# A change to a kernel

A Trainium2 kernel in raw Bass. Each change is traced through the code before it is run; then its result is given, and at the end why.

## The inputs

From the reference program:

~~~python
kernel_name = 'mk_seq_postln_d2_jaxref_r8_5dfd17'
~~~

The reference program's inputs, by name, type and shape:

~~~text
L0_attn_x: float32 [2, 1024, 128]
L0_attn_basis_q: float32 [32, 128]
L0_attn_phase_q: float32 [128, 32]
L0_attn_amp_q: float32 [128, 32]
L0_attn_basis_k: float32 [32, 128]
L0_attn_phase_k: float32 [128, 32]
L0_attn_amp_k: float32 [128, 32]
L0_attn_basis_v: float32 [32, 128]
L0_attn_phase_v: float32 [128, 32]
L0_attn_amp_v: float32 [128, 32]
L0_attn_basis_o: float32 [32, 128]
L0_attn_phase_o: float32 [128, 32]
L0_attn_amp_o: float32 [128, 32]
L0_ffn_router_w: float32 [128, 8]
L0_ffn_w1: float32 [8, 128, 512]
L0_ffn_b1: float32 [8, 512]
L0_ffn_w2: float32 [8, 512, 128]
L0_ffn_b2: float32 [8, 128]
L0_ffn_sw1: float32 [128, 512]
L0_ffn_sb1: float32 [512]
L0_ffn_sw2: float32 [512, 128]
L0_ffn_sb2: float32 [128]
L1_attn_W_in: float32 [128, 512]
L1_attn_conv_w: float32 [256, 1, 4]
L1_attn_conv_b: float32 [256]
L1_attn_W_x: float32 [256, 40]
L1_attn_W_dt: float32 [8, 256]
L1_attn_b_dt: float32 [256]
L1_attn_A_log: float32 [256, 16]
L1_attn_D: float32 [256]
L1_attn_W_out: float32 [256, 128]
L1_ffn_cn_w1: float32 [128, 128]
L1_ffn_cn_b1: float32 [128]
L1_ffn_cn_w2: float32 [128, 64]
L1_ffn_cn_b2: float32 [64]
L1_ffn_cn_w3: float32 [64, 32]
L1_ffn_cn_b3: float32 [32]
L1_ffn_cn_w4: float32 [32, 1]
L1_ffn_cn_b4: float32 [1]
L1_ffn_gc_w1: float32 [128, 64]
L1_ffn_gc_b1: float32 [64]
L1_ffn_gc_w2: float32 [64, 32]
L1_ffn_gc_b2: float32 [32]
L1_ffn_gc_w3: float32 [32, 1]
L1_ffn_gc_b3: float32 [1]
L1_ffn_adaptive_range: float32 [1]
~~~

## The kernel

This version passes the check below. Parts that the changes do not touch are left out, as marked.

~~~python
from contextlib import ExitStack
import concourse.bass as bass
from concourse import mybir
F32 = mybir.dt.float32
BF16 = mybir.dt.bfloat16
I32 = mybir.dt.int32
ALU = mybir.AluOpType
ACT = mybir.ActivationFunctionType
AX = mybir.AxisListType.X
P = 128
B, L, C = 2, 1024, 128
NTOK = B * L
NT = NTOK // P
CH = 512
NCH = NTOK // CH
HEADS, HD, HARM = 16, 8, 32
UNITS = B * HEADS
ROWS = 9 * HD
TOP = 8 * HD
UNIT_LOADED, TWIN_LOADED = 6 * 16, 4 * 16
ALL_UNITS = UNITS // 4 * UNIT_LOADED
KT = L // P
SCALE = HD ** -0.5
EPS = 1e-5
TWO_PI = 6.283185307179586
PI_HI = 6.28125
PI_MID = 0.0019350051879882812
PI_LO = TWO_PI - PI_HI - PI_MID
ROUND = 12582912.0
EXP, FF, CAP = 8, 512, 640
FT, ST = FF // P, CAP // P
SLOTS = EXP * CAP
SHARED_SCALE = 0.1
EXP_FLOOR = -87.3
GATE_EPS = 1.1920929e-07
DIN, ST_N, TAPS, RANK = 256, 16, 4, 8
DT = DIN // P
SCANS = B * DT * ST_N
HRING = 4
LOG_RATE_MAX = 80.0
CYCLES = 3
NET_LOADS = 22
NET_STEPS = 6
ARENA = 33 * 1024
B1_ROW, SB1_ROW, CONVB_ROW, BDT_ROW, D_ROW, CNB1_ROW, BROWS = 0, 32, 36, 38, 40, 42, 43
NPROB = 4
ITEMS, T_AT = 17, 4
MAXT_READ = 16 + T_AT + 1
LAST_READ = 16 + ITEMS + ITEMS * (UNITS - 2) + 1
class Chain:
    def __init__(self, eng, sem):
        self.eng, self.sem, self.n = eng, sem, 0
    def __call__(self, ins):
        self.mark(ins)
        self.wait()
    def mark(self, ins):
        ins.then_inc(self.sem, 1)
        self.n += 1
        return ins
    def wait(self):
        self.eng.wait_ge(self.sem, self.n)
def build(nc, a, out):
    ctx = ExitStack()
    with ctx:
        def sb(name, shape, dt=F32):
            return ctx.enter_context(nc.sbuf_tensor(name, shape, dt))
        def sem(name):
            return ctx.enter_context(nc.semaphore(name))
        def dram(name, shape, dt=F32):
            return nc.dram_tensor(name, shape, dt, kind="Internal").ap()
        pair = [ctx.enter_context(nc.psum_tensor(f"pair{i}", [P, 2 * CH], F32)) for i in range(4)]
        bank = [pair[i // 2][:, (i % 2) * CH:(i % 2 + 1) * CH] for i in range(8)]
# ... lines 73 to 82 left out
        ident = sb("ident", [P, P])
        ident_b = sb("ident_b", [P, P], BF16)
        xnum = sb("xnum", [P, NT, C + 1])
        xres = xnum[:, :, 0:C]
# ... lines 87 to 94 left out
        AR = sb("arena", [P, ARENA])
        used = [0]
        def ar(nfloat):
            at = used[0]
            used[0] += nfloat
            assert used[0] <= ARENA, used[0]
            return AR[:, at:at + nfloat]
# ... lines 102 to 138 left out
        before = sb("before", [P, P], BF16)
# ... lines 140 to 144 left out
        R = {n: sb("r_" + n, [P, EXP, NT]) for n in ("lg", "ls", "ex", "gates", "t1", "t2")}
        RW = {n: sb("rw_" + n, [P, 2, EXP, NT]) for n in ("mask", "incl", "pos", "keep", "t")}
# ... lines 147 to 185 left out
        U_PAIR, GATE_PAIR, DELTA_PAIR, BC_PAIR = (0, 1, 0, 3), (2, 3, 2, 2), (0, 3, 2, 0), (1, 1)
# ... lines 187 to 192 left out
        wout = sb("wout", [P, DT, C])
        sel = sb("sel", [96, 2 * ST_N, P], BF16)
        cw1, cw2, cw3, cw4 = (sb(f"cw{j + 1}", [P, n]) for j, n in enumerate((P, P // 2, P // 4, 1)))
        cb2, cb3, cb4 = sb("cb2", [P, 1]), sb("cb3", [P, 1]), sb("cb4", [P, 1])
        gw = [sb(f"gw{j}", sh) for j, sh in ((1, [P, 64]), (2, [64, 32]), (3, [32, 1]))]
        gb1, gb2, gb3 = sb("gb1", [64, 1]), sb("gb2", [32, 1]), sb("gb3", [P, 1])
        w4b, gw3b = sb("w4b", [P, P]), sb("gw3b", [32, P])
        rng = sb("rng", [P, 1])
        sgn = sb("sgn", [P, 1])
        gmean = sb("gmean", [P, 2, B])
        g1, g2, gf = sb("g1", [64, B]), sb("g2", [32, B]), sb("gf", [P, B])
        c_in = sb("c_in", [P, 4, B])
        ln_stats = sb("ln_stats", [P, NT, 6])
        lnv = sb("lnv", [P, NT, 2])
        def one(tile, g):
            return tile[:, bass.ds(g, 1), :].rearrange("p o n -> p (o n)")
        S = {}
        def s_(name):
            if name not in S:
                S[name] = sem(name)
            return S[name]
        def ln_start(dve, v, ch, t0, n):
            for t in range(t0, t0 + n):
                ch.mark(v.bn_stats(ln_stats[:, t, :], xres[:, t, :]))
            ch.wait()
            for t in range(t0, t0 + n):
                ch.mark(v.bn_aggr(lnv[:, t, :], ln_stats[:, t, :]))
            ch.wait()
            v.tensor_scalar(lnv[:, t0:t0 + n, 1], lnv[:, t0:t0 + n, 1], EPS, None, ALU.add).then_inc(s_("ln_var"), 1)
        def ln_end(dve, v, ch, t0, n, count, ready):
            dve.wait_ge(s_("ln_sqrt"), count)
            ch(v.reciprocal(lnv[:, t0:t0 + n, 1], lnv[:, t0:t0 + n, 1]))
            for t in range(t0, t0 + n):
                last = v.tensor_scalar(xres[:, t, :], xres[:, t, :], lnv[:, t, 0:1], lnv[:, t, 1:2], ALU.subtract, ALU.mult)
                last.then_inc(s_(ready), 1)
        block = ctx.enter_context(nc.Block())
        @block.sync
        def _(sp):
# ... lines 231 to 256 left out
            def column(t):
                return t.rearrange("(p o) -> p o", o=1)
            def everywhere(t):
                return bass.AP(tensor=t.tensor, offset=0, ap=[[0, P], [1, 1]])
            for dst, src in [(cw1[:, :], a[f + "cn_w1"]), (cw2[:, :], a[f + "cn_w2"])] + \
# ... lines 262 to 264 left out
                    [(cb3[32 * j:32 * j + 32, :], column(a[f + "cn_b3"])) for j in range(4)] + \
                    [(gw[j][:, :], a[f + f"gc_w{j + 1}"]) for j in range(3)] + \
                    [(gb1[:, :], column(a[f + "gc_b1"])), (gb2[:, :], column(a[f + "gc_b2"])),
                     (cb4[:, :], everywhere(a[f + "cn_b4"])), (gb3[:, :], everywhere(a[f + "gc_b3"])),
                     (rng[:, :], everywhere(a[f + "adaptive_range"]))]:
                sp.dma_start(dst, src).then_inc(s_("net_loaded"), 16)
# ... lines 271 to 292 left out
            def load_max(count, slot, m):
                sp.wait_ge(s_("ring_read"), count)
                sp.dma_start(qbuf[96:99, slot, :], mT[0:24, m, :]).then_inc(s_(f"max_loaded{slot}"), 16)
            def load_heads(u, n, loaded):
                row, b = (u % HEADS) * HD, u // HEADS
                for par in range(2):
                    src = bass.AP(tensor=head_out_d.tensor, offset=(u * 2 + par) * (HD + 1) * L,
                                  ap=[[2 * (HD + 1) * L, n], [L, HD], [1, L]])
                    sp.dma_start(o_par[row:row + n * HD, par, b * L:(b + 1) * L], src).then_inc(s_(loaded), 16)
            def load_dens(b, loaded):
                for par in range(2):
                    src = bass.AP(tensor=head_out_d.tensor, offset=((b * HEADS * 2 + par) * (HD + 1) + HD) * L,
                                  ap=[[L // 4, 4], [2 * (HD + 1) * L, HEADS], [1, L // 4]])
                    sp.dma_start(den[64 * b:64 * b + 64, par, :], src).then_inc(s_(loaded), 16)
# ... lines 307 to 353 left out
            def load_weights(e, s):
                sp.dma_start(w1r[:, s, :], bass.AP(tensor=a["L0_ffn_w1"].tensor, offset=e * C * FF, ap=[[FF, C], [1, FF]]))\
                    .then_inc(s_(f"expert_loaded{s}"), 16)
                sp.dma_start(w2r[:, s, :, :], bass.AP(tensor=a["L0_ffn_w2"].tensor, offset=e * FF * C,
                                                      ap=[[C, P], [P * C, FT], [1, C]])).then_inc(s_(f"expert_loaded{s}"), 16)
            def load_slots(e, s):
                sp.dma_start(xer[:, s, :, :], bass.AP(tensor=slot_x_d.tensor, offset=e * CAP * (C + 1),
                                                      ap=[[C + 1, P], [P * (C + 1), ST], [1, C + 1]]))\
                    .then_inc(s_(f"slots_loaded{s}"), 16)
# ... lines 363 to 368 left out
            def expert_io(i, s):
                e = 2 * i + s
                sp.wait_ge(s_("xeT_done"), e + 1)
                sp.wait_ge(s_("number_kept"), e + 1)
                load_slots(e + 2, s)
                sp.wait_ge(s_("ye_ready"), e + 2)
                load_weights(e + 2, s)
# ... lines 376 to 395 left out
            def twist(i, h):
                sp.wait_ge(s_("state_ready"), NCH * i + 2 * h + 2)
                for dst, src in ((0, 64), (64, 0)):
                    sp.dma_start(tw_in[dst:dst + 64, 2 * h:2 * h + 2, :].rearrange("p c n -> p (c n)"),
                                 xT[src:src + 64, h * L:(h + 1) * L]).then_inc(s_(f"loaded{h}"), 16)
# ... lines 401 to 409 left out
        def _(pool):
# ... lines 411 to 422 left out
            pool.wait_ge(s_("qk_cleared"), 1)
            ch(g.memset(ident_b[:], 0.0))
            ch(g.affine_select(out=ident_b[:], in_=ident_b[:], compare_op=ALU.not_equal, fill=1.0, base=0,
                               pattern=[[-1, P]], channel_multiplier=1))
            ch.mark(g.memset(neg1[:, :], -1.0))
            ch(g.memset(vst[:, :, :, :], 0.0))
            ch(g.memset(vst[:, :, :, HD:HD + 1], 1.0))
            def stage_v(u, s):
                src = vtok[:, :, :, :, :].rearrange("p b h k d -> p (b h) k d")
                return g.tensor_copy(vst[:, s, :, 0:HD], src[:, bass.ds(u, 1), :, :].rearrange("p o k d -> p (o k) d"))
# ... lines 433 to 454 left out
                def __init__(self, start):
                    self.start, self.n = start, 0
                def __call__(self, ins):
                    ins.then_inc(s_("pool_chain"), 1)
                    self.n += 1
                    pool.wait_ge(s_("pool_chain"), self.start + self.n)
# ... lines 461 to 483 left out
            split_max(0, 0, ch)
            ch(g.memset(sel[:], 0.0))
            split_max(1, 1, ch)
            def clear_sel(q):
                ch(g.affine_select(out=sel[:], in_=sel[:], compare_op=ALU.not_equal, fill=1.0, base=-32 * q,
                                   pattern=[[-1, 2 * ST_N], [0, P]], channel_multiplier=1))
            def make_expand():
# ... lines 491 to 533 left out
            def scatter_y(s, k):
                g.indirect_dma_start(out=picked_d[:, :],
                                     out_offset=bass.IndirectOffsetOnAxis(ap=back_i[:, s, k:k + 1], axis=0),
                                     in_=yer[:, s, k, :], in_offset=None).then_inc(s_(f"ye_stored{s}"), 16)
# ... lines 538 to 569 left out
            def finish_delta(q):
                g.tensor_tensor(delta[:, q, :], delta[:, q, :], sp_l[:, q, :], ALU.add).then_inc(s_("later_terms"), 1)
            def finish_du(q):
                pool.wait_ge(s_("later_terms"), 2 * q - 1)
                g.tensor_tensor(du[:, q, :], delta[:, q, :], uu[:, q, :], ALU.mult).then_inc(s_("later_terms"), 1)
# ... lines 575 to 591 left out
        def _(act):
# ... lines 593 to 625 left out
            def exps(G, kt, w):
                act.wait_ge(s_("st_done"), G + 2)
                act.wait_ge(s_("probs_free"), G + 1)
                sc.activation(probs[:, kt % NPROB, :], st_pair[kt % 2][:, :], ACT.Exp, scale=SCALE)\
                    .then_inc(s_("exp_done"), 1)
# ... lines 631 to 641 left out
                sc.copy(pvs[:, s % 2, :], pv_bank).then_inc(s_("pv_copied"), 1)
                if last and s == 3:
                    act.wait_ge(s_("pv_copied"), UNITS + 1)
                    for qh in range(2):
                        dst = bass.AP(tensor=head_out_d.tensor, offset=(u * 2 + 1) * (HD + 1) * L + qh * CH,
                                      ap=[[L, HD + 1], [1, CH]])
                        act.dma_start(dst, pvs[64 + 32 * qh:64 + 32 * qh + HD + 1, 1, :]).then_inc(s_("head_stored1"), 16)
            with act.Fori(0, UNITS // 4 - 1) as i:
                for s in range(4):
                    unit(i, s, False)
            for s in range(4):
                unit(UNITS // 4 - 1, s, True)
            for b in range(B):
                for gi in (2 * b, 2 * b + 1):
                    act.wait_ge(s_("ln_var"), gi + 1)
                    sc.activation(lnv[:, 4 * gi:4 * gi + 4, 1], lnv[:, 4 * gi:4 * gi + 4, 1], ACT.Sqrt).then_inc(s_("ln_sqrt"), 1)
                for c in (2 * b, 2 * b + 1):
                    act.wait_ge(s_("xT_done"), 1 * NCH + c + 1)
                    sc.copy(xT[:, c * CH:(c + 1) * CH], bank[c][:, :]).then_inc(s_("x_turned"), 1)
            act.wait_ge(s_("biasT_ready"), 1)
            act.wait_ge(s_("logits_shifted"), 1)
            sc.activation(R["ex"][:, :, :], R["ls"][:, :, :], ACT.Exp).then_inc(s_("gate_exp"), 1)
            for c in range(NCH):
                if c >= 2:
                    act.wait_ge(s_("shared_done"), c - 1)
                for f in range(FT):
                    act.wait_ge(s_("shared_up"), c * FT + f + 1)
                    sc.activation(hsT[:, c % 2, f, :], bank[f][:, :], ACT.Silu, bias=biasT[:, SB1_ROW + f:SB1_ROW + f + 1])\
                        .then_inc(s_("shared_act"), 1)
            def expert_act(i, s):
                e = 2 * i + s
                act.wait_ge(s_("ye_done"), e + 1)
                for f in range(FT):
                    act.wait_ge(s_("up_done"), FT * e + f + 1)
                    sc.activation(hT[:, f, :].rearrange("p (h n) -> p h n", h=2),
                                  pair[1 + f % 2][:, :].rearrange("p (h n) -> p h n", h=2)[:, :, 0:CAP // 2],
                                  ACT.Silu, bias=biasT[:, bass.ds(FT * e + f, 1)]).then_inc(s_("up_act"), 1)
            with act.Fori(0, EXP // 2) as i:
                for s in range(2):
                    expert_act(i, s)
            act.wait_ge(s_("mask_ready"), 3)
            for gi in range(1, 4):
                act.wait_ge(s_(f"picked{gi}"), 2 * 16)
                for tt in range(4 * gi, 4 * gi + 4):
                    ins = sc.activation(picked[:, 0, tt, :], picked[:, 0, tt, :], ACT.Identity, scale=rt2[:, 4, 0, tt:tt + 1])
                ins.then_inc(s_("first_scaled"), 1)
            def copy_x2T(c):
                act.wait_ge(s_("xT_done"), 2 * NCH + c + 1)
                sc.copy(xT[:, c * CH:(c + 1) * CH], bank[c][:, :]).then_inc(s_("x_turned"), 1)
            for gi in range(4):
                act.wait_ge(s_("ln_var"), 4 + gi + 1)
                sc.activation(lnv[:, 4 * gi:4 * gi + 4, 1], lnv[:, 4 * gi:4 * gi + 4, 1], ACT.Sqrt).then_inc(s_("ln_sqrt"), 1)
                if gi >= 2:
                    copy_x2T(gi - 2)
            def last_tap(q):
                d = q % DT
                act.wait_ge(s_("u_in_done"), q + 1)
                sc.activation(uu[:, q, :], pair[U_PAIR[q]][:, :], ACT.Identity, bias=biasT[:, CONVB_ROW + d:CONVB_ROW + d + 1],
                              scale=convw[:, d, TAPS - 1:TAPS]).then_inc(s_("last_tap"), 1)
            def silu_gate(q):
                act.wait_ge(s_("gate_done"), q + 1)
                sc.activation(gate[:, q, :], pair[GATE_PAIR[q]][:, :], ACT.Silu).then_inc(s_("gate_ready"), 1)
            def silu_u(q):
                act.wait_ge(s_("taps_done"), q + 1)
                sc.activation(uu[:, q, :], uu[:, q, :], ACT.Silu).then_inc(s_("u_ready"), 1)
            def bc_part1(b):
                act.wait_ge(s_("bc_done"), b + 1)
                sl, src = slice(b * L, (b + 1) * L), pair[BC_PAIR[b]]
                sc.copy(low[96:96 + RANK, sl], src[96:96 + RANK, :]).then_inc(s_("low_ready"), 1)
                sc.copy(b_rows[0:ST_N, sl], src[0:ST_N, :]).then_inc(s_("bc_1"), 1)
                sc.copy(bc_parts[0:96, sl], src[0:96, :]).then_inc(s_("bc_1"), 1)
            def bc_part2(b):
                act.wait_ge(s_("bc_rest"), b + 1)
                sl = slice(b * L, (b + 1) * L)
                sc.copy(bc_p2[0:96, sl], bc_r[0:96, sl]).then_inc(s_("bc_2"), 1)
            def exp_abs(q):
                act.wait_ge(s_("delta_done"), q + 1)
                bias = biasT[:, BDT_ROW + q % 2:BDT_ROW + q % 2 + 1]
                sc.activation(sp_l[:, q, :], pair[DELTA_PAIR[q]][:, :], ACT.Abs, bias=bias).then_inc(s_("sp_abs"), 1)
                act.wait_ge(s_("sp_abs"), q + 1)
                sc.activation(du[:, q, :], sp_l[:, q, :], ACT.Exp, scale=-1.0).then_inc(s_("sp_exp"), 1)
            last_tap(0)
            copy_x2T(2)
            copy_x2T(3)
            silu_gate(0)
            last_tap(1)
            silu_u(0)
            silu_gate(1)
            last_tap(2)
            silu_gate(2)
            silu_u(1)
            last_tap(3)
            silu_u(2)
            bc_part1(0)
            silu_gate(3)
            silu_u(3)
            bc_part2(0)
            act.wait_ge(s_("rate_step"), 1)
            sc.activation(alog[:, :, :], alog[:, :, :], ACT.Exp).then_inc(s_("rate_step"), 1)
            exp_abs(0)
            bc_part1(1)
            exp_abs(1)
            exp_abs(2)
            bc_part2(1)
            exp_abs(3)
            for q in range(B * DT):
                act.wait_ge(s_("sp_exp"), q + 1)
                act.wait_ge(s_("sp_w_ready"), q + 1)
                sc.activation(sp_l[:, q, :], sp_w[:, q, :], ACT.Ln).then_inc(s_("sp_ln"), 1)
            act.wait_ge(s_("rate_step"), 3)
            act.wait_ge(s_("sp_relu"), B * DT)
            for k in range(SCANS):
                q, n = k // ST_N, k % ST_N
                if q == 0 and n == 0:
                    act.wait_ge(s_("first_terms"), 1)
                if q > 0 and n == 0:
                    act.wait_ge(s_("later_terms"), 2 * q - 1)
                if k >= 2:
                    act.wait_ge(s_("h_ready"), k - 1)
                sc.activation(dA_pair[k % 2][:, :], delta[:, q, :], ACT.Exp, scale=alog[:, q % DT, n:n + 1])\
                    .then_inc(s_("dA_ready"), 1)
            def copy_x3T(c):
                act.wait_ge(s_("xT_done"), 3 * NCH + c + 1)
                sc.copy(xT[:, c * CH:(c + 1) * CH], bank[c][:, :]).then_inc(s_("state_ready"), 1)
            for gi in range(4):
                act.wait_ge(s_("ln_var"), 8 + gi + 1)
                sc.activation(lnv[:, 4 * gi:4 * gi + 4, 1], lnv[:, 4 * gi:4 * gi + 4, 1], ACT.Sqrt).then_inc(s_("ln_sqrt"), 1)
                if gi >= 2:
                    copy_x3T(gi - 2)
            copy_x3T(2)
            copy_x3T(3)
            act.wait_ge(s_("net_loaded"), NET_LOADS * 16)
            def global_act(n, dst, src, function, bias, scale=1.0):
                act.wait_ge(s_("global_mm"), n + 1)
                sc.activation(dst, src, function, bias=bias, scale=scale).then_inc(s_("global_act"), 1)
            def gelu1(i, h, k):
                act.wait_ge(s_(f"net_mm{h}"), NET_STEPS * i + k + 1)
                sc.activation(m1[:, 2 * h + k, :], bank[2 * h + k][:, :], ACT.Gelu, bias=biasT[:, CNB1_ROW:CNB1_ROW + 1])\
                    .then_inc(s_(f"net_act{h}"), 1)
            def gelu2(i, h):
                act.wait_ge(s_(f"net_mm{h}"), NET_STEPS * i + 3)
                sc.activation(m2[:, h, :], bank[4 + h][:, :], ACT.Gelu, bias=cb2[:, :]).then_inc(s_(f"net_act{h}"), 1)
            def gelu3(i, h):
                rows = slice(64 * h, 64 * h + 64)
                act.wait_ge(s_(f"net_mm{h}"), NET_STEPS * i + 4)
                sc.activation(m3[rows, :], bank[6][rows, :], ACT.Gelu, bias=cb3[rows, :]).then_inc(s_(f"net_act{h}"), 1)
            def tanh(i, h):
                for k in range(2):
                    act.wait_ge(s_(f"net_mm{h}"), NET_STEPS * i + 4 + k + 1)
                    act.wait_ge(s_("state_ready"), NCH * i + 2 * h + 2)
                    sc.activation(tf[:, 2 * h + k, :], bank[2 * h + k][:, :], ACT.Tanh, bias=cb4[:, :], scale=0.5)\
                        .then_inc(s_(f"net_act{h}"), 1)
            gelu1(0, 0, 0)
            gelu1(0, 0, 1)
            act.wait_ge(s_("mean_ready"), 1)
            global_act(0, g1[:, :], bank[7][0:64, 0:B], ACT.Gelu, gb1[:, :])
            gelu2(0, 0)
            global_act(1, g2[:, :], bank[7][0:32, 0:B], ACT.Gelu, gb2[:, :])
            gelu3(0, 0)
            global_act(2, gf[:, :], bank[7][:, 0:B], ACT.Tanh, gb3[:, :], 0.5)
            for i in range(CYCLES):
                if i > 0:
                    gelu3(i, 0)
                gelu1(i, 1, 0)
                gelu1(i, 1, 1)
                tanh(i, 0)
                gelu2(i, 1)
                if i + 1 < CYCLES:
                    gelu1(i + 1, 0, 0)
                gelu3(i, 1)
                if i + 1 < CYCLES:
                    gelu1(i + 1, 0, 1)
                    gelu2(i + 1, 0)
                tanh(i, 1)
            for gi in range(4):
                act.wait_ge(s_("ln_var"), 12 + gi + 1)
                sc.activation(lnv[:, 4 * gi:4 * gi + 4, 1], lnv[:, 4 * gi:4 * gi + 4, 1], ACT.Sqrt).then_inc(s_("ln_sqrt"), 1)
        @block.vector
        def _(dve):
            v = nc.vector
            ch = Chain(dve, s_("dve_chain"))
            dve.wait_ge(s_("phase_loaded"), 4 * 16)
            ph = wph[:, :, :].rearrange("p j h -> p (j h)")
            ch(v.tensor_scalar(wtmp[:, 1, :], ph, 1.0 / TWO_PI, 0.25, ALU.mult, ALU.add))
            ch(v.tensor_scalar(wtmp[:, 0, :], wtmp[:, 1, :], ROUND, None, ALU.add))
            ch(v.tensor_scalar(wtmp[:, 1, :], wtmp[:, 0, :], ROUND, None, ALU.subtract))
            ch(v.scalar_tensor_tensor(wtmp[:, 0, :], wtmp[:, 1, :], -PI_HI, ph, ALU.mult, ALU.add))
            ch(v.scalar_tensor_tensor(wtmp[:, 2, :], wtmp[:, 1, :], -PI_MID, wtmp[:, 0, :], ALU.mult, ALU.add))
            ch(v.scalar_tensor_tensor(wtmp[:, 0, :], wtmp[:, 1, :], -PI_LO, wtmp[:, 2, :], ALU.mult, ALU.add))
            ch(v.tensor_scalar(wtmp[:, 2, :], wtmp[:, 0, :], TWO_PI / 4, 3.1415925, ALU.add, ALU.min))
            v.tensor_scalar(wtmp[:, 0, :], wtmp[:, 2, :], -3.1415925, None, ALU.max).then_inc(s_("args_ready"), 1)
            for c in range(1, NCH, 2):
                dve.wait_ge(s_("xT_done"), c + 1)
                v.tensor_copy(xT[:, c * CH:(c + 1) * CH], bank[c][:, :]).then_inc(s_("xT_copied_v"), 1)
            dve.wait_ge(s_("sin_done"), 1)
            dve.wait_ge(s_("amp_loaded"), 4 * 16)
            v.tensor_tensor(wtmp[:, 2, :], wtmp[:, 1, :], wam[:, :, :].rearrange("p j h -> p (j h)"), ALU.mult)\
                .then_inc(s_("wcos_ready"), 1)
            dve.wait_ge(s_("wcosT_done"), 1)
            v.tensor_copy(wcosT[:], bank[4][:, 0:P]).then_inc(s_("wcos_ready"), 1)
            dve.wait_ge(s_("weff_done"), 1)
            for j in range(4):
                v.tensor_copy(weff[:, j, :], bank[4 + j][:, 256:256 + C]).then_inc(s_("weff_copied"), 1)
            dve.wait_ge(s_("weff_done"), 2)
            v.tensor_copy(biasT[:, :], bank[5][:, 0:BROWS]).then_inc(s_("biasT_ready"), 1)
            n = 0
            for b in range(B):
                for w, split in ((0, q_split), (1, k_split)):
                    for c in (2 * b, 2 * b + 1):
                        dve.wait_ge(s_("part1_done"), n + 1)
                        if n >= 4:
                            dve.wait_ge(s_("split_done"), n - 3)
                        v.tensor_tensor(resid[:, n % 4, :], bank[4 * w + c][:, :], split[:, 0, c * CH:(c + 1) * CH],
                                        ALU.subtract).then_inc(s_("resid_done"), 1)
                        dve.wait_ge(s_("resid_done"), n + 1)
                        dve.wait_ge(s_("part2_done"), n + 1)
                        v.tensor_tensor(split[:, 2, c * CH:(c + 1) * CH], resid[:, n % 4, :],
                                        split[:, 1, c * CH:(c + 1) * CH], ALU.subtract).then_inc(s_("split_done"), 1)
                        n += 1
            def reduce_pass(v_unit, mslot, item0, maxT_slot):
                item = item0
                for n in range(16):
                    if n == T_AT and maxT_slot is not None:
                        dve.wait_ge(s_("ring_full"), item + 1)
                        v.tensor_copy(mT[0:24, maxT_slot, :], ring_bank[item % 3][0:24, 0:P]).then_inc(s_("ring_read"), 1)
                        item += 1
                    dve.wait_ge(s_("ring_full"), item + 1)
                    v.reduce_max(mx[:, mslot, n // 2, n % 2:n % 2 + 1], ring_bank[item % 3], AX).then_inc(s_("ring_read"), 1)
                    item += 1
                if v_unit >= 2:
                    dve.wait_ge(s_("max_split"), v_unit - 1)
                dve.wait_ge(s_("ring_read"), item)
                v.tensor_tensor(rowmax[:, mslot, :], mx[:, mslot, :, 0], mx[:, mslot, :, 1], ALU.max)\
                    .then_inc(s_("max_ready"), 1)
            reduce_pass(0, 0, 0, None)
            reduce_pass(1, 1, 16, 0)
            def normalise(b, dens, spread_banks):
                rows, sl = slice(64 * b, 64 * b + 64), slice(b * L, (b + 1) * L)
                dve.wait_ge(s_(dens), (4, 2)[b] * 16)
                ch(v.tensor_tensor(den[rows, 0, :], den[rows, 0, :], den[rows, 1, :], ALU.add))
                v.reciprocal(den[rows, 1, :], den[rows, 0, :]).then_inc(s_("recip_ready"), 1)
                dve.wait_ge(s_(f"o_loaded{b}"), 4 * 16)
                ch(v.tensor_tensor(o_par[:, 0, sl], o_par[:, 0, sl], o_par[:, 1, sl], ALU.add))
                for h in range(2):
                    c = 2 * b + h
                    dve.wait_ge(s_("recip_spread"), c + 1)
                    v.tensor_tensor(onorm[:, c * CH:(c + 1) * CH], o_par[:, 0, c * CH:(c + 1) * CH], spread_banks[h],
                                    ALU.mult).then_inc(s_("onorm_ready"), 1)
            def project(b, out_banks):
                for h in range(2):
                    gi = 2 * b + h
                    dve.wait_ge(s_("attn_done"), gi + 1)
                    xg = xres[:, 4 * gi:4 * gi + 4, :]
                    ch(v.tensor_tensor(xg, xg, out_banks[h].rearrange("p (t c) -> p t c", t=4), ALU.add))
                    ln_start(dve, v, ch, 4 * gi, 4)
            def unit(i, s, last):
                u = 4 * i + s
                dve.wait_ge(s_(f"max_loaded{(s - 1) % 4}"), 16 * (i + (1 if s else 0)) + 16)
                if not (last and s >= 2):
                    reduce_pass(u + 2, s % 2, 33 + ITEMS * u, (s + 1) % 2)
                elif s == 2:
                    dve.wait_ge(s_("ring_full"), 33 + ITEMS * u + 1)
                    v.tensor_copy(mT[0:24, 1, :], ring_bank[0][0:24, 0:P]).then_inc(s_("ring_read"), 1)
                    normalise(0, "o_loaded0", bank[1:3])
                else:
                    project(0, bank[0:2])
            for i in range(UNITS // 4):
                for s in range(4):
                    unit(i, s, i == UNITS // 4 - 1)
            for gi in range(2):
                ln_end(dve, v, ch, 4 * gi, 4, gi + 1, "x1_ready")
            normalise(1, "den_loaded1", bank[5:7])
            project(1, (bank[7], bank[5]))
            for gi in range(2, 4):
                ln_end(dve, v, ch, 4 * gi, 4, gi + 1, "x1_ready")
            et = lambda ap: ap.rearrange("p e t -> p t e")
            over_e = lambda ap: ap.unsqueeze(1).to_broadcast([P, EXP, NT])
            lg, ls, ex, gates, t1, t2 = (R[n][:, :, :] for n in ("lg", "ls", "ex", "gates", "t1", "t2"))
            mask, incl, pos, keep, tw = (RW[n][:, :, :, :] for n in ("mask", "incl", "pos", "keep", "t"))
            dve.wait_ge(s_("logits_done"), 1)
            ch(v.tensor_copy(lg, bank[4][:, 0:NT * EXP].rearrange("p (t e) -> p e t", e=EXP)))
            ch(v.reduce_max(rt[:, 0, :], et(lg), AX))
            v.tensor_tensor(ls, lg, over_e(rt[:, 0, :]), ALU.subtract).then_inc(s_("logits_shifted"), 1)
            dve.wait_ge(s_("logits_shifted"), 1)
            ch(v.scalar_tensor_tensor(t1, ls, 0.0, rank[:, :, :], ALU.is_equal, ALU.mult))
            ch(v.reduce_max(rt[:, 1, :], et(t1), AX))
            ch(v.tensor_tensor(mask[:, 0], t1, over_e(rt[:, 1, :]), ALU.is_equal))
            v.tensor_copy(mask_b[:, 0], mask[:, 0]).then_inc(s_("mask_ready"), 1)
            def place(w):
                et2 = lambda ap: ap.rearrange("p (e t) -> p e t", e=EXP)
                flat = lambda ap: ap.rearrange("p e t -> p (e t)")
                earlier, totals = bank[5 + 2 * w][:, 0:EXP * NT], bank[5 + 2 * w][:, EXP * NT:2 * EXP * NT]
                dve.wait_ge(s_("places_done"), w + 1)
                ch(v.tensor_tensor_scan(flat(incl[:, w]), carry[:, :], totals, 0.0, ALU.mult, ALU.add))
                ch(v.tensor_tensor(tw[:, w], incl[:, w], et2(totals), ALU.subtract))
                ch(v.tensor_tensor(pos[:, w], tw[:, w], et2(earlier), ALU.add))
                if w == 0:
                    ch.mark(v.tensor_scalar(cap1[:, :], incl[:, 0, :, NT - 1], float(CAP), None, ALU.min))
                else:
                    ch(v.tensor_tensor(pos[:, 1], pos[:, 1], cap1[:, :].unsqueeze(2).to_broadcast([P, EXP, NT]), ALU.add))
                ch.mark(v.scalar_tensor_tensor(flat(keep[:, w]), flat(pos[:, w]), float(CAP), flat(mask[:, w]), ALU.is_lt, ALU.mult))
                ch(v.tensor_tensor(tw[:, w], pos[:, w], first[:, :, :], ALU.add))
                ch(v.tensor_tensor(tw[:, w], tw[:, w], keep[:, w], ALU.mult))
                ch(v.tensor_reduce(rt2[:, 0, w], et(tw[:, w]), AX, ALU.add))
                v.tensor_tensor(slot_i[:, w], rt2[:, 0, w], spill[:, :], ALU.add).then_inc(s_("slot_ready"), 1)
            place(0)
            ch(v.tensor_scalar(t2, ls, EXP_FLOOR, None, ALU.max))
            ch(v.scalar_tensor_tensor(t1, mask[:, 0], EXP_FLOOR, t2, ALU.mult, ALU.add))
            ch(v.reduce_max(rt[:, 2, :], et(t1), AX))
            ch(v.tensor_tensor(t2, t1, over_e(rt[:, 2, :]), ALU.is_equal))
            ch(v.tensor_tensor(t1, t2, rank[:, :, :], ALU.mult))
            ch(v.reduce_max(rt[:, 3, :], et(t1), AX))
            ch(v.tensor_tensor(mask[:, 1], t1, over_e(rt[:, 3, :]), ALU.is_equal))
            v.tensor_copy(mask_b[:, 1], mask[:, 1]).then_inc(s_("mask_ready"), 1)
            dve.wait_ge(s_("gate_exp"), 1)
# ... lines 957 to 1040 left out
            def bc_rest(b):
                sl = slice(b * L, (b + 1) * L)
                dve.wait_ge(s_("bc_1"), 2 * b + 2)
                v.tensor_tensor(bc_r[0:96, sl], pair[BC_PAIR[b]][0:96, :], bc_parts[0:96, sl], ALU.subtract)\
                    .then_inc(s_("bc_rest"), 1)
            def bc_split(b):
                sl = slice(b * L, (b + 1) * L)
                dve.wait_ge(s_("bc_2"), b + 1)
                dve.wait_ge(s_("bc_rest"), b + 1)
                ch(v.tensor_copy(bc_parts[32:64, sl], bc_p2[32:64, sl]))
                v.tensor_tensor(bc_parts[64:96, sl], bc_r[64:96, sl], bc_p2[64:96, sl], ALU.subtract)\
                    .then_inc(s_("bc_ready"), 1)
# ... lines 1053 to 1080 left out
            def scan(k):
                dve.wait_ge(s_("dA_ready"), k + 1)
                dve.wait_ge(s_("dBu_ready"), k + 1)
                if k >= HRING:
                    dve.wait_ge(s_("y_added"), k - HRING + 1)
                v.tensor_tensor_scan(hh[:, k % HRING, :], dA_pair[k % 2][:, :], dBu[:, k % HRING, :], 0.0, ALU.mult, ALU.add)\
                    .then_inc(s_("h_ready"), 1)
            def weigh(k):
                dve.wait_ge(s_("h_ready"), k + 1)
                dve.wait_ge(s_("c_ready"), k + 1)
                v.tensor_tensor(hh[:, k % HRING, :], hh[:, k % HRING, :], c_pair[:, :], ALU.mult)\
                    .then_inc(s_("hc_ready"), 1)
            def finish_y(q):
                d = q % DT
                dve.wait_ge(s_("y_added"), ST_N * (q + 1))
                v.scalar_tensor_tensor(uu[:, q, :], uu[:, q, :], biasT[:, D_ROW + d:D_ROW + d + 1], y_pair[:, :],
                                       ALU.mult, ALU.add).then_inc(s_("y_read"), 1)
                dve.wait_ge(s_("y_read"), q + 1)
                v.tensor_tensor(gate[:, q, :], gate[:, q, :], uu[:, q, :], ALU.mult).then_inc(s_("y_ready"), 1)
# ... lines 1100 to 1107 left out
            dve.wait_ge(s_("net_loaded"), NET_LOADS * 16)
            ch.mark(v.tensor_copy(gw3b[:, :], gw[2][:, 0:1].to_broadcast([32, P])))
            ch.mark(v.tensor_copy(w4b[:, :], cw4[:, 0:1].to_broadcast([P, P])))
            ch(v.tensor_scalar(cb4[:, :], cb4[:, :], 0.5, None, ALU.mult))
            ch(v.tensor_scalar(gb3[:, :], gb3[:, :], 0.5, None, ALU.mult))
            for gi in range(4):
                dve.wait_ge(s_("mixer_out"), gi + 1)
# ... lines 1115 to 1117 left out
                if gi > 0:
                    ln_end(dve, v, ch, 4 * gi - 4, 4, 8 + gi, "x3_ready")
            ln_end(dve, v, ch, 12, 4, 12, "x3_ready")
            for b in range(B):
                dve.wait_ge(s_("state_ready"), 2 * b + 2)
                ch(v.tensor_reduce(gmean[:, 0, b:b + 1], xT[:, b * L:(b + 1) * L], AX, ALU.add))
            v.tensor_scalar(gmean[:, 1, :], gmean[:, 0, :], 1.0 / L, None, ALU.mult).then_inc(s_("mean_ready"), 1)
            ch(v.tensor_scalar(c_in[:, 3, 0:1], rng[:, :], sgn[:, :], 0.3, ALU.mult, ALU.mult))
            dve.wait_ge(s_("global_act"), 3)
            ch(v.tensor_scalar(c_in[:, 0, :], gf[:, :], 0.7, None, ALU.mult))
            ch(v.tensor_scalar(c_in[:, 1, :], c_in[:, 0, :], rng[:, :], 0.1, ALU.mult, ALU.add))
            ch(v.tensor_scalar(c_in[:, 2, :], c_in[:, 1, :], sgn[:, :], None, ALU.mult))
            def half(tile, h):
                return tile[:, 2 * h:2 * h + 2, :].rearrange("p c n -> p (c n)")
            def steady(i, h):
                dve.wait_ge(s_(f"loaded{h}"), ALL_UNITS + 32 * (i + 1))
                dve.wait_ge(s_("state_ready"), NCH * i + 2 * h + 2)
                ch.mark(v.scalar_tensor_tensor(half(base, h), half(tw_in, h), c_in[:, 2, h:h + 1], xT[:, h * L:(h + 1) * L],
                                               ALU.mult, ALU.add))
            def update(i, h):
                for k in range(2):
                    c = 2 * h + k
                    dve.wait_ge(s_(f"net_act{h}"), NET_STEPS * i + 4 + k + 1)
                    ch(v.scalar_tensor_tensor(prod[:, c, :], tf[:, c, :], c_in[:, 3, 0:1], tw_in[:, c, :], ALU.mult, ALU.mult))
                    v.tensor_tensor(xT[:, c * CH:(c + 1) * CH], base[:, c, :], prod[:, c, :], ALU.add)\
                        .then_inc(s_("state_ready"), 1)
            def add_back(gi):
                dve.wait_ge(s_("back_done"), gi + 1)
                xg = xres[:, 4 * gi:4 * gi + 4, :]
                ch(v.tensor_tensor(xg, xg, bank[gi][:, :].rearrange("p (t c) -> p t c", t=4), ALU.add))
                ln_start(dve, v, ch, 4 * gi, 4)
# ... lines 1149 to 1164 left out
        def _(pe):
# ... lines 1166 to 1202 left out
            def ring_wait(item):
                if item >= 3:
                    pe.wait_ge(s_("ring_read"), item - 2)
            def s_pair(slot, qt, item):
                ring_wait(item + 1)
                t.matmul(ring_bank[item % 3], qbuf[0:TOP, slot, qt * P:(qt + 1) * P], kbuf[0:TOP, slot, 0:CH],
                         start=True, stop=True).then_inc(s_("ring_full"), 1)
                t.matmul(ring_bank[(item + 1) % 3], q2[TOP:P, slot, qt * P:(qt + 1) * P], k2[TOP:P, slot, :],
                         start=True, stop=True).then_inc(s_("ring_full"), 1)
            def max_T(m, mslot, item):
                pe.wait_ge(s_("max_split"), m + 1)
                ring_wait(item)
                t.matmul(ring_bank[item % 3][0:24, 0:P], mparts[:, mslot, :], ident_b[:], start=True, stop=True)\
                    .then_inc(s_("ring_full"), 1)
            def st_half(slot, kt, h):
                return t.matmul(st_pair[kt % 2][:, h * CH:(h + 1) * CH], kbuf[0:99, slot, kt * P:(kt + 1) * P],
                                qbuf[0:99, slot, h * CH:(h + 1) * CH], start=True, stop=True)
# ... lines 1220 to 1245 left out
            def project(c, dst):
                pe.wait_ge(s_("onorm_ready"), c + 1)
                for k in range(4):
                    last = t.matmul(dst[:, k * P:(k + 1) * P], onorm[:, (4 * c + k) * P:(4 * c + k + 1) * P],
                                    weff[:, 3, :], start=True, stop=True)
                last.then_inc(s_("attn_done"), 1)
# ... lines 1252 to 1297 left out
            def x1_T(c):
                pe.wait_ge(s_("x1_ready"), 4 * c + 4)
                for k in range(4):
                    last = t.transpose(bank[c][:, k * P:(k + 1) * P], xres[:, 4 * c + k, :], ident[:])
                last.then_inc(s_("xT_done"), 1)
            def logits(c):
                pe.wait_ge(s_("x_turned"), c + 1)
                for tt in range(4 * c, 4 * c + 4):
                    last = t.matmul(bank[4][:, tt * EXP:(tt + 1) * EXP], xT[:, tt * P:(tt + 1) * P], rw[:, :],
                                    start=True, stop=True)
                return last
# ... lines 1309 to 1321 left out
            def shared_up(c):
                for f in range(FT):
                    if c > 0:
                        pe.wait_ge(s_("shared_act"), (c - 1) * FT + f + 1)
                    t.matmul(bank[f][:, :], sw1[:, f * P:(f + 1) * P], xT[:, c * CH:(c + 1) * CH], start=True, stop=True)\
                        .then_inc(s_("shared_up"), 1)
            def shared_down(c):
                pe.wait_ge(s_("shared_act"), (c + 1) * FT)
                for k in range(4):
                    for f in range(FT):
                        last = t.matmul(bank[4 + c][:, k * C:(k + 1) * C], hsT[:, c % 2, f, k * P:(k + 1) * P], sw2[:, f, :],
                                        start=f == 0, stop=f == FT - 1)
                last.then_inc(s_("shared_down"), 1)
            def places(w):
                pe.wait_ge(s_("mask_ready"), w + 1)
                mb = mask_b[:, w].rearrange("p e t -> p (e t)")
                t.matmul(bank[5 + 2 * w][:, 0:EXP * NT], before[:, :], mb, start=True, stop=True)
                t.matmul(bank[5 + 2 * w][:, EXP * NT:2 * EXP * NT], ones_b[:, :], mb, start=True, stop=True)\
                    .then_inc(s_("places_done"), 1)
            places(0)
            shared_up(0)
            places(1)
            shared_up(1)
            pe.wait_ge(s_("slot_ready"), 2)
            shared_down(0)
            for c in range(1, NCH):
                if c + 1 < NCH:
                    shared_up(c + 1)
                shared_down(c)
            def slots_T(s, count):
                pe.wait_ge(s_(f"slots_loaded{s}"), count)
                for k in range(ST):
                    last = t.transpose(pair[0][:, k * P:(k + 1) * P], xer[:, s, k, 0:C], ident[:])
                last.then_inc(s_("xeT_done"), 1)
            def expert(i, s, last_e):
                e = 2 * i + s
                pe.wait_ge(s_("xeT_ready"), e + 1)
                pe.wait_ge(s_(f"expert_loaded{s}"), 32 * (i + 1))
                for f in range(FT):
                    pe.wait_ge(s_("up_act"), FT * e + f + 2)
                    for h in range(2):
                        last = t.matmul(pair[1 + f % 2][:, h * CH:h * CH + CAP // 2], w1r[:, s, f * P:(f + 1) * P],
                                        xeT[:, s, h * (CAP // 2):(h + 1) * (CAP // 2)], start=True, stop=True)
                    last.then_inc(s_("up_done"), 1)
                if not last_e:
                    slots_T(1 - s, 16 * (i + 1 + s))
                pe.wait_ge(s_("up_act"), FT * (e + 1) + 3)
                pe.wait_ge(s_("ye_ready"), e + 1)
                for k in range(ST):
                    dst = bank[2 + k][:, 0:C] if last_e else pair[3][:, k * C:(k + 1) * C]
                    for f in range(FT):
                        last = t.matmul(dst, hT[:, f, k * P:(k + 1) * P], w2r[:, s, f, :], start=f == 0, stop=f == FT - 1)
                    if last_e or k == ST - 1:
                        last.then_inc(s_("ye_done"), 1)
            pe.wait_ge(s_("shared_act"), NCH * FT)
            pe.wait_ge(s_("shared_done"), NCH)
            pe.sem_inc(s_("up_act"), 3)
            pe.sem_inc(s_("ye_done"), 1)
            slots_T(0, 16)
            with pe.Fori(0, EXP // 2 - 1) as i:
                for s in range(2):
                    expert(i, s, False)
            for s in range(2):
                expert(EXP // 2 - 1, s, s == 1)
            pe.wait_ge(s_("ye_ready"), EXP + ST)
            def x2_T(c):
                pe.wait_ge(s_("x2_ready"), 4 * c + 4)
                for k in range(4):
                    last = t.transpose(bank[c][:, k * P:(k + 1) * P], xres[:, 4 * c + k, :], ident[:])
                last.then_inc(s_("xT_done"), 1)
            x2_T(0)
            x2_T(1)
            pe.wait_ge(s_("mixer_loaded"), 6 * 16)
            pe.wait_ge(s_("x_turned"), NCH + 2)
            def tokens(q, h):
                at = (q // DT) * L + h * CH
                return slice(at, at + CH)
            def u_in(q):
                for h in range(2):
                    last = t.matmul(pair[U_PAIR[q]][:, h * CH:(h + 1) * CH], win[:, (q % DT) * P:(q % DT + 1) * P],
                                    xT[:, tokens(q, h)], start=True, stop=True)
                last.then_inc(s_("u_in_done"), 1)
            def gate_in(q):
                for h in range(2):
                    last = t.matmul(pair[GATE_PAIR[q]][:, h * CH:(h + 1) * CH],
                                    win[:, DIN + (q % DT) * P:DIN + (q % DT + 1) * P], xT[:, tokens(q, h)],
                                    start=True, stop=True)
                last.then_inc(s_("gate_done"), 1)
            def bc(b):
                pe.wait_ge(s_("u_ready"), DT * b + DT)
                for h in range(2):
                    for d in range(DT):
                        last = t.matmul(pair[BC_PAIR[b]][0:104, h * CH:(h + 1) * CH], wx3[:, d, :],
                                        uu[:, DT * b + d, h * CH:(h + 1) * CH], start=d == 0, stop=d == DT - 1)
                last.then_inc(s_("bc_done"), 1)
            def delta_in(q):
                pe.wait_ge(s_("low_ready"), q // DT + 1)
                for h in range(2):
                    last = t.matmul(pair[DELTA_PAIR[q]][:, h * CH:(h + 1) * CH],
                                    wdt[96:96 + RANK, (q % DT) * P:(q % DT + 1) * P], low[96:96 + RANK, tokens(q, h)],
                                    start=True, stop=True)
                last.then_inc(s_("delta_done"), 1)
            u_in(0)
            x2_T(2)
            x2_T(3)
            gate_in(0)
            pe.wait_ge(s_("x_turned"), NCH + 4)
            u_in(1)
            gate_in(1)
            pe.wait_ge(s_("taps_done"), 1)
            u_in(2)
            pe.wait_ge(s_("gate_ready"), 1)
            gate_in(2)
            pe.wait_ge(s_("gate_ready"), 2)
            u_in(3)
            pe.wait_ge(s_("wx3_ready"), 1)
            pe.wait_ge(s_("taps_done"), 2)
            bc(0)
            pe.wait_ge(s_("gate_ready"), 3)
            gate_in(3)
            pe.wait_ge(s_("taps_done"), 3)
            delta_in(0)
            pe.wait_ge(s_("bc_rest"), 1)
            bc(1)
            pe.wait_ge(s_("taps_done"), 4)
            delta_in(1)
            pe.wait_ge(s_("gate_ready"), 4)
            delta_in(2)
            pe.wait_ge(s_("sp_relu"), 1)
            delta_in(3)
            pe.wait_ge(s_("bc_ready"), B)
            pe.wait_ge(s_("sp_relu"), B * DT)
            def spread_c(k):
                at = k // (DT * ST_N) * L
                for h in range(2):
                    ins = t.matmul(c_pair[:, h * CH:(h + 1) * CH], sel[:, ST_N + k % ST_N, :],
                                   bc_parts[0:96, at + h * CH:at + (h + 1) * CH], start=True, stop=True)
                ins.then_inc(s_("c_ready"), 1)
            def add_y(k):
                n = k % ST_N
                if n == 0 and k > 0:
                    pe.wait_ge(s_("y_read"), k // ST_N)
                for h in range(2):
                    ins = t.matmul(y_pair[:, h * CH:(h + 1) * CH], ident[:], hh[:, k % HRING, h * CH:(h + 1) * CH],
                                   start=n == 0, stop=n == ST_N - 1)
                ins.then_inc(s_("y_added"), 1)
            spread_c(0)
            for k in range(SCANS):
                pe.wait_ge(s_("hc_ready"), k + 1)
                if k + 1 < SCANS:
                    spread_c(k + 1)
                add_y(k)
            for c in range(NCH):
                pe.wait_ge(s_("y_ready"), DT * (c // 2) + DT)
                pe.wait_ge(s_("h_ready"), SCANS)
                pe.wait_ge(s_("hc_ready"), SCANS)
                for k in range(4):
                    at = (c % 2) * CH + k * P
                    for d in range(DT):
                        last = t.matmul(bank[c][:, k * P:(k + 1) * P], gate[:, DT * (c // 2) + d, at:at + P], wout[:, d, :],
                                        start=d == 0, stop=d == DT - 1)
                last.then_inc(s_("mixer_out"), 1)
            for c in range(NCH):
                pe.wait_ge(s_("x3_ready"), 4 * c + 4)
                for k in range(4):
                    last = t.transpose(bank[c][:, k * P:(k + 1) * P], xres[:, 4 * c + k, :], ident[:])
                last.then_inc(s_("xT_done"), 1)
            pe.wait_ge(s_("net_loaded"), NET_LOADS * 16)
            def global_layer(n, w, src, dst):
                if n:
                    pe.wait_ge(s_("global_act"), n)
                else:
                    pe.wait_ge(s_("mean_ready"), 1)
                t.matmul(dst, w, src, start=True, stop=True).then_inc(s_("global_mm"), 1)
            def layer1(i, h, k):
                c = 2 * h + k
                pe.wait_ge(s_("state_ready"), NCH * i + c + 1)
                t.matmul(bank[c][:, :], cw1[:, :], xT[:, c * CH:(c + 1) * CH], start=True, stop=True)\
                    .then_inc(s_(f"net_mm{h}"), 1)
            def layer2(i, h):
                for k in range(2):
                    pe.wait_ge(s_(f"net_act{h}"), NET_STEPS * i + k + 1)
                    last = t.matmul(bank[4 + h][64 * k:64 * k + 64, :], cw2[:, :], m1[:, 2 * h + k, :], start=True, stop=True)
                last.then_inc(s_(f"net_mm{h}"), 1)
            def layer3(i, h):
                pe.wait_ge(s_(f"net_act{h}"), NET_STEPS * i + 3)
                for k in range(2):
                    at = 32 * (2 * h + k)
                    last = t.matmul(bank[6][at:at + 32, :], cw3[64 * k:64 * k + 64, :], m2[64 * k:64 * k + 64, h, :],
                                    start=True, stop=True)
                last.then_inc(s_(f"net_mm{h}"), 1)
            def layer4(i, h):
                pe.wait_ge(s_(f"net_act{h}"), NET_STEPS * i + 4)
                for c in (2 * h, 2 * h + 1):
                    t.matmul(bank[c][:, :], w4b[32 * c:32 * c + 32, :], m3[32 * c:32 * c + 32, :], start=True, stop=True)\
                        .then_inc(s_(f"net_mm{h}"), 1)
            def back(c):
                pe.wait_ge(s_("state_ready"), NCH * CYCLES + c + 1)
                for k in range(4):
                    last = t.transpose(bank[c][:, k * P:(k + 1) * P], xT[:, c * CH + k * P:c * CH + (k + 1) * P], ident[:])
                last.then_inc(s_("back_done"), 1)
            layer1(0, 0, 0)
            layer1(0, 0, 1)
            global_layer(0, gw[0][:, :], gmean[:, 1, :], bank[7][0:64, 0:B])
            layer2(0, 0)
            global_layer(1, gw[1][:, :], g1[:, :], bank[7][0:32, 0:B])
            layer3(0, 0)
            global_layer(2, gw3b[:, :], g2[:, :], bank[7][:, 0:B])
            for i in range(CYCLES):
                if i > 0:
                    layer3(i, 0)
                layer1(i, 1, 0)
                layer1(i, 1, 1)
                layer4(i, 0)
                layer2(i, 1)
                if i + 1 < CYCLES:
                    layer1(i + 1, 0, 0)
                layer3(i, 1)
                if i + 1 < CYCLES:
                    layer1(i + 1, 0, 1)
                    layer2(i + 1, 0)
                else:
                    back(0)
                    back(1)
                layer4(i, 1)
            back(2)
            back(3)
_INS = ["L0_attn_x"] + [f"L0_attn_{w}_{j}" for j in "qkvo" for w in ("basis", "phase", "amp")]
_INS += [f"L0_ffn_{n}" for n in ("router_w", "w1", "b1", "w2", "b2", "sw1", "sb1", "sw2", "sb2")]
_INS += [f"L1_attn_{n}" for n in ("W_in", "conv_w", "conv_b", "W_x", "W_dt", "b_dt", "A_log", "D", "W_out")]
_INS += [f"L1_ffn_cn_{w}{j}" for j in (1, 2, 3, 4) for w in "wb"] + [f"L1_ffn_gc_{w}{j}" for j in (1, 2, 3) for w in "wb"]
_INS += ["L1_ffn_adaptive_range"]
_OUTS = [((B, L, C), "float32")]
def kernel(**inputs):
    import numpy as np
    import concourse.bacc as bacc
    from concourse.bass_utils import run_bass_kernel_spmd
    nc = bacc.Bacc("TRN2", target_bir_lowering=False, num_devices=1)
    arrays = {f"in_{n}": np.ascontiguousarray(inputs[n]) for n in _INS}
    a = {n: nc.dram_tensor(f"in_{n}", arrays[f"in_{n}"].shape, mybir.dt.from_np(arrays[f"in_{n}"].dtype),
                           kind="ExternalInput").ap() for n in _INS}
    shape, dtype = _OUTS[0]
    out = nc.dram_tensor("out_0", shape, mybir.dt.from_np(np.dtype(dtype)), kind="ExternalOutput").ap()
    build(nc, a, out)
    r = run_bass_kernel_spmd(nc, [arrays], core_ids=[0])
    return r.results[0]["out_0"]
~~~

## The check

Each version is built for the chip and then run in the instruction-level simulator with its race detector on. The run must end, and the outputs must be finite and agree with the reference within bounds. A version can fail by a data race, a semaphore race, a deadlock, NaN or inf, wrong values, a read of memory that it has not written, or a refusal by the build. The simulator fills memory that was never written with NaN and refuses most reads of bytes that still belong to an earlier tile.

## Change 1, to the kernel above

~~~diff
--- before.py
+++ after.py
@@ -794,11 +794,11 @@
             gelu1(0, 0, 0)
             gelu1(0, 0, 1)
             act.wait_ge(s_("mean_ready"), 1)
-            global_act(0, g1[:, :], bank[7][0:64, 0:B], ACT.Gelu, gb1[:, :])
+            global_act(0, g1[:, :], bank[5][0:64, 0:B], ACT.Gelu, gb1[:, :])
             gelu2(0, 0)
-            global_act(1, g2[:, :], bank[7][0:32, 0:B], ACT.Gelu, gb2[:, :])
+            global_act(1, g2[:, :], bank[5][0:32, 0:B], ACT.Gelu, gb2[:, :])
             gelu3(0, 0)
-            global_act(2, gf[:, :], bank[7][:, 0:B], ACT.Tanh, gb3[:, :], 0.5)
+            global_act(2, gf[:, :], bank[5][:, 0:B], ACT.Tanh, gb3[:, :], 0.5)
             for i in range(CYCLES):
                 if i > 0:
                     gelu3(i, 0)
@@ -1481,6 +1481,12 @@
                         last = t.matmul(bank[c][:, k * P:(k + 1) * P], gate[:, DT * (c // 2) + d, at:at + P], wout[:, d, :],
                                         start=d == 0, stop=d == DT - 1)
                 last.then_inc(s_("mixer_out"), 1)
+            def warm(n):
+                for _ in range(n):
+                    t.matmul(bank[7][:, CH // 4:CH], ident_b[0:96, :], sel[:, 0:3, :].rearrange("p s n -> p (s n)"),
+                             start=True, stop=True)
+            pe.wait_ge(s_("x3_ready"), 1)
+            warm(8)
             for c in range(NCH):
                 pe.wait_ge(s_("x3_ready"), 4 * c + 4)
                 for k in range(4):
@@ -1522,23 +1528,29 @@
                 last.then_inc(s_("back_done"), 1)
             layer1(0, 0, 0)
             layer1(0, 0, 1)
-            global_layer(0, gw[0][:, :], gmean[:, 1, :], bank[7][0:64, 0:B])
+            warm(2)
+            global_layer(0, gw[0][:, :], gmean[:, 1, :], bank[5][0:64, 0:B])
             layer2(0, 0)
-            global_layer(1, gw[1][:, :], g1[:, :], bank[7][0:32, 0:B])
+            global_layer(1, gw[1][:, :], g1[:, :], bank[5][0:32, 0:B])
+            warm(2)
             layer3(0, 0)
-            global_layer(2, gw3b[:, :], g2[:, :], bank[7][:, 0:B])
+            global_layer(2, gw3b[:, :], g2[:, :], bank[5][:, 0:B])
             for i in range(CYCLES):
                 if i > 0:
+                    warm(2)
                     layer3(i, 0)
                 layer1(i, 1, 0)
                 layer1(i, 1, 1)
                 layer4(i, 0)
+                warm(2)
                 layer2(i, 1)
+                warm(2)
                 if i + 1 < CYCLES:
                     layer1(i + 1, 0, 0)
                 layer3(i, 1)
                 if i + 1 < CYCLES:
                     layer1(i + 1, 0, 1)
+                    warm(2)
                     layer2(i + 1, 0)
                 else:
                     back(0)
~~~

### Trace

1. The hunks, in order.
 - ACT hunk: the three `global_act` sources move from `bank[7]` to `bank[5]`, with the same rows (0:64, 0:32, all) and columns 0:B = 0:2.
 - PE hunk after the mixer: it defines `warm(n)`, n matmuls into `bank[7][:, CH // 4:CH]` from `ident_b[0:96, :]` and `sel[:, 0:3, :]`, with no increment. It adds `pe.wait_ge(s_("x3_ready"), 1)` and `warm(8)`.
 - PE hunk in the net: the three `global_layer` destinations move to `bank[5]`. `warm(2)` is added at seven places: two in the prologue and five in the loop (one under `i > 0`, one under `i + 1 < CYCLES`).

2. Are the operands of `warm` legal?
 - `ident_b` is [128, 128] BF16, so `[0:96, :]` gives K = 96, M = 128.
 - `sel` is [96, 32, 128] BF16. `sel[:, 0:3, :]` flattens to [96, 384], contiguous, K = 96. The dtypes match.
 - `bank[7]` is `pair[3][:, 512:1024]`, an AP that other lines already slice. Columns 128:512 are 384 fp32, 1536 bytes, inside one 2 KiB bank. The output is [128, 384], which agrees with M and N.
 - `t` is the tensor engine in this function, and the loop name `_` is local to `warm`. Legal.

3. Are the bytes that `warm` reads written?
 - `ch(g.memset(ident_b[:], 0.0))` and the `affine_select` fill all of `ident_b`. `max_T` on PE already reads it behind `max_split`.
 - `ch(g.memset(sel[:], 0.0))` covers every element of `sel`, and `clear_sel` rewrites `out=sel[:]` whole.
 - The first `warm` follows PE's wait `hc_ready >= SCANS`. `weigh` waits for `h_ready`, and `scan` waits for `dBu_ready`. `spread_c` has by then read `sel[:, 16..31, :]`, which the same whole-tensor instructions produce as columns 0:3.
 - `make_expand` is left out, so whether it touches `sel` is not visible. The printed writers are complete long before this point. The values are 0 and 1, so no NaN arises from them.

4. Is `bank[7]` free when `warm(8)` begins?
 - The assignment of `dA_pair`, `c_pair` and `y_pair` to pairs is left out, so each could contain bank 7.
 - For the dA pairs, the readers are the scans: `pe.wait_ge(s_("h_ready"), SCANS)` covers them, and each scan waited for its ACT write.
 - For `c_pair`, the reader is `weigh`: `hc_ready >= SCANS` covers it.
 - For `y_pair`, the reader is `finish_y`. At c = 2 and 3 PE waits `y_ready >= DT * 1 + DT = 4`, and each `y_ready` follows a DVE wait on `y_read >= q + 1`. All four reads are over.
 - The same three waits clear bank 5. Mixer outputs go to banks 0 to 3 only, so the DVE reads during layer norm stay off bank 7.

5. Could `x3_ready >= 1` deadlock? It is placed after all four `mixer_out` increments in PE order. DVE calls its first `ln_end` at gi = 1, needing `mixer_out >= 2` and `ln_sqrt >= 9`. ACT gives that after `ln_var >= 9`, which DVE raised at gi = 0. None of these needs a PE instruction after the wait. The next PE wait is `x3_ready >= 4` at c = 0, a higher count of the same semaphore. No cycle.

6. Who else uses bank 7 from here? Layer 1, layer 4 and the transposes use banks 0 to 3, layer 2 uses 4 and 5, layer 3 uses 6, and the global layers now use 5. No printed line reads bank 7 again, so `warm` meets only its own earlier writes. The Trainium skill's TensorE page states that matmuls start and complete in program order. All `warm` calls read `ident_b[0:96, :]`, which starts at partition 0, so two different row tiles do not meet in the bank. Each has `start=True, stop=True`, which clears written-bits of bank 7 only.

7. The doubtful move: bank 5 is also `bank[4 + h]` for h = 1. Can `layer2(0, 1)` overwrite the global results, or collide with ACT's read?
 - PE order: `global_layer(0)`, `layer2(0, 0)` to bank 4, `global_layer(1)`, `layer3(0, 0)`, `global_layer(2)`, `layer1(0, 1, 0)` to bank 2, `layer1(0, 1, 1)` to bank 3, `layer4(0, 0)` to banks 0 and 1, then `layer2(0, 1)` to bank 5.
 - `layer2(0, 1)`, k = 0, waits `net_act1 >= 1`. Only `gelu1(0, 1, 0)` can raise it first.
 - ACT order: `gelu1(0,0,0)`, `gelu1(0,0,1)`, `global_act(0)`, `gelu2(0,0)`, `global_act(1)`, `gelu3(0,0)`, `global_act(2)`, then `gelu1(0, 1, 0)`. The increment therefore belongs to an instruction behind the last global read on the same queue.
 - Does its completion cover `global_act(2)`? The skill's PSUM page calls the ScalarE queue strict FIFO and says an engine-attached update fires on completion. Under that order the read of bank 5 is over when `net_act1` becomes 1. The printed `first_scaled` increment, on only the last of four ACT instructions, uses the same order.

8. Do the global layers collide among themselves in bank 5?
 - n = 0 waits `mean_ready >= 1`; ACT reads after `global_mm >= 1`.
 - n = 1 writes rows 0:32 after `global_act >= 1`, so the first read is done.
 - n = 2 writes 128 rows after `global_act >= 2`.
 - Each read waits `global_mm >= n + 1`.
 - In between, `layer2(0, 0)` and `gelu2(0, 0)` use bank 4, a separate bank.
 - K differs (128, 64, 32 for n = 0, 1, 2; 128 for layer 2), and every successor waits for an ACT result derived from its predecessor, or, for `layer2(0, 1)`, behind it by step 7. No overlap.

9. Stale bits or data in bank 5? All matmuls there have `start=True`, including both halves of `layer2`, which write rows 0:64 and 64:128. `layer2(0, 1)` fills all 512 columns, overwriting the two global columns, before `gelu2(0, 1)` reads behind `net_mm1 >= 3`. Those three are two from layer 1 and one from layer 2, since `warm` adds none.

10. A middle and last cycle.
 - i = 1: `layer2(1, 1)` waits `net_act1 >= 7`, past `gelu2(0, 1)`, which was the third increment. The prior read of bank 5 is done.
 - i = 2: the wait is 13, and `back(0)` uses bank 0 after `state_ready >= 13`.
 - Added `warm` calls only delay PE; no count changes.

11. Weighing. No printed line leads to a fault. The riskiest access is the write of bank 5 by `layer2(0, 1)` after `global_act(2)`. It is closed by `pe.wait_ge(s_(f"net_act{h}"), NET_STEPS * i + k + 1)` with h = 1, together with ACT's queue order. A remaining doubt is the unseen `make_expand`. The forecast is a pass.

Verdict before the run: it passes the check (chance of passing: 88 in 100).

### Result

The version passed the check. It also gave the right result on a Trainium2 chip.

## Why change 1 passed

A near version failed with a data race:

~~~text
PsumBankConflict: PSUM bank conflict (core 0): Activation READ(pair3) and the earlier PE WRITE(pair3) both use PSUM bank 7, partitions 0-31, and nothing orders them: the earlier instruction is PE instruction #2388 and engine Activation is only synchronized with PE instructions through #2386.
Prior Instruction I-8424 :  PE Matmult out=[dt.float32@pair3_set+640:[[1024, 128], [1, 384]]] in=[dt.bfloat16@sel_set:[[4096, 96], [1, 384]], dt.bfloat16@ident_b_set:[[128, 96], [1, 128]]] start_tensor_calc=True stop_tensor_calc=True tile_size=(128, 128) tile_position=(0, 0) 
[cut]
~~~

From that version to this one:

~~~diff
--- before.py
+++ after.py
@@ -795,9 +795,9 @@
             gelu1(0, 0, 1)
             act.wait_ge(s_("mean_ready"), 1)
-            global_act(0, g1[:, :], bank[7][0:64, 0:B], ACT.Gelu, gb1[:, :])
+            global_act(0, g1[:, :], bank[5][0:64, 0:B], ACT.Gelu, gb1[:, :])
             gelu2(0, 0)
-            global_act(1, g2[:, :], bank[7][0:32, 0:B], ACT.Gelu, gb2[:, :])
+            global_act(1, g2[:, :], bank[5][0:32, 0:B], ACT.Gelu, gb2[:, :])
             gelu3(0, 0)
-            global_act(2, gf[:, :], bank[7][:, 0:B], ACT.Tanh, gb3[:, :], 0.5)
+            global_act(2, gf[:, :], bank[5][:, 0:B], ACT.Tanh, gb3[:, :], 0.5)
             for i in range(CYCLES):
                 if i > 0:
@@ -1530,10 +1530,10 @@
             layer1(0, 0, 1)
             warm(2)
-            global_layer(0, gw[0][:, :], gmean[:, 1, :], bank[7][0:64, 0:B])
+            global_layer(0, gw[0][:, :], gmean[:, 1, :], bank[5][0:64, 0:B])
             layer2(0, 0)
-            global_layer(1, gw[1][:, :], g1[:, :], bank[7][0:32, 0:B])
+            global_layer(1, gw[1][:, :], g1[:, :], bank[5][0:32, 0:B])
             warm(2)
             layer3(0, 0)
-            global_layer(2, gw3b[:, :], g2[:, :], bank[7][:, 0:B])
+            global_layer(2, gw3b[:, :], g2[:, :], bank[5][:, 0:B])
             for i in range(CYCLES):
                 if i > 0:
~~~

The easiest place to break is sharing one PSUM bank between the tiny global network and other PE writes. `warm` writes `bank[7][:, CH // 4:CH]`, with no increment, while ACT works. In this version the global results are in bank 5, and no printed line reads bank 7 after `warm` begins.

The near version kept `bank[7]` in `global_layer` and `global_act`. Its message names an Activation read of bank 7, partitions 0-31, and PE #2388, with ACT synchronized only through #2386. This is likely `global_act(1)`, which reads `bank[7][0:32, 0:B]`: the two matmuls of `warm(2)` follow `global_layer(1)`, whose `global_mm` increment is the last thing ACT waited for. The columns differ, but the message and the skill's PSUM page both count a conflict by bank and 32-partition quadrant, not by address.

Bank 5 has one other writer in this span, `layer2(0, 1)`. Its `pe.wait_ge(s_(f"net_act{h}"), NET_STEPS * i + k + 1)` needs `net_act1` at 1. That comes from `gelu1(0, 1, 0)`, queued on ACT behind `global_act(2)`; the skill page calls that queue strict FIFO. `layer2(0, 0)` writes bank 4.

The trace in hindsight. Step 7 decided it, with step 6: it found the second writer of bank 5 and the wait that holds it back.

Step 1 is false in "`warm(2)` is added at seven places: two in the prologue and five in the loop". The diff has six: two in the prologue and four in the loop. Nothing later rests on that count.

Step 3 left `make_expand` open, and step 4 left the pairs behind `dA_pair`, `c_pair` and `y_pair` unseen. The pass shows that neither gave a fault in the simulator, and the chip run gave the right result. Steps 4 and 6 asked whether `warm` could meet a reader of its own bank, the fault the near version shows, and step 6 rightly found no printed reader of bank 7 after `warm` begins.

To carry over. When matmuls without an increment are added to fill PE time, check that no ScalarE or VectorE access can use their PSUM bank and quadrant meanwhile, even at other columns. When results are moved to another bank for this, follow that bank's next writer to the wait that covers the last read.
